# A change to a kernel

A Trainium2 kernel in raw Bass. Each change is traced through the code before it is run; then its result is given, and at the end why.

## The inputs

The reference program's inputs, by name, type and shape:

~~~text
L0_attn_x: float32 [4, 1024, 128]
L0_attn_Wz0: float32 [128, 128]
L0_attn_bz0: float32 [128]
L0_attn_Wh0: float32 [128, 128]
L0_attn_bh0: float32 [128]
L0_attn_Wz1: float32 [128, 128]
L0_attn_bz1: float32 [128]
L0_attn_Wh1: float32 [128, 128]
L0_attn_bh1: float32 [128]
L0_ffn_slot_init: float32 [64, 128]
L0_ffn_w1: float32 [256, 64]
L0_ffn_b1: float32 [64]
L0_ffn_w2: float32 [64, 64]
L0_ffn_b2: float32 [64]
L0_ffn_tau: float32 [1]
L0_ffn_Wih: float32 [384, 128]
L0_ffn_Whh: float32 [384, 128]
L0_ffn_bih: float32 [384]
L0_ffn_bhh: float32 [384]
L0_ffn_wq: float32 [128, 32]
L0_ffn_bq: float32 [32]
L0_ffn_wk: float32 [128, 32]
L0_ffn_bk: float32 [32]
L0_ffn_wv: float32 [128, 128]
L0_ffn_bv: float32 [128]
L0_ffn_ln_g: float32 [128]
L0_ffn_ln_b: float32 [128]
L0_ffn_wvp: float32 [128, 128]
L0_ffn_bvp: float32 [128]
L0_ffn_wo: float32 [128, 128]
L0_ffn_bo: float32 [128]
L1_attn_Wq: float32 [128, 128]
L1_attn_bq: float32 [128]
L1_attn_Wk: float32 [128, 128]
L1_attn_bk: float32 [128]
L1_attn_Wv: float32 [128, 128]
L1_attn_bv: float32 [128]
L1_attn_Wo: float32 [128, 128]
L1_attn_bo: float32 [128]
L1_attn_sample_idx: int32 [35]
L1_ffn_gate_w: float32 [2, 128]
L1_ffn_w1: float32 [2, 128, 512]
L1_ffn_b1: float32 [2, 512]
L1_ffn_w2: float32 [2, 512, 128]
L1_ffn_b2: float32 [2, 128]
L1_ffn_sw1: float32 [128, 512]
L1_ffn_sb1: float32 [512]
L1_ffn_sw2: float32 [512, 128]
L1_ffn_sb2: float32 [128]
L2_attn_Wq: float32 [128, 1024]
L2_attn_bq: float32 [1024]
L2_attn_Wk: float32 [128, 1024]
L2_attn_bk: float32 [1024]
L2_attn_Wv: float32 [128, 1024]
L2_attn_bv: float32 [1024]
L2_attn_Wo: float32 [1024, 128]
L2_attn_bo: float32 [128]
L2_ffn_router_w: float32 [8, 128]
L2_ffn_w13: float32 [8, 128, 512]
L2_ffn_w2: float32 [8, 256, 128]
L3_attn_norm_w: float32 [128]
L3_attn_skip_w: float32 [256, 128]
L3_attn_in_w: float32 [256, 128]
L3_attn_conv_w: float32 [256, 1, 4]
L3_attn_conv_b: float32 [256]
L3_attn_wd1: float32 [64, 256]
L3_attn_wd2: float32 [256, 64]
L3_attn_wd2_b: float32 [256]
L3_attn_wb: float32 [16, 256]
L3_attn_wc: float32 [16, 256]
L3_attn_A_log: float32 [256, 16]
L3_attn_W_D: float32 [256]
L3_attn_out_w: float32 [128, 256]
L3_ffn_Wr: float32 [128, 8]
L3_ffn_br: float32 [8]
L3_ffn_W1: float32 [8, 128, 512]
L3_ffn_b1: float32 [8, 512]
L3_ffn_W2: float32 [8, 512, 128]
L3_ffn_b2: float32 [8, 128]
~~~

## The kernel

This version passes the check below. Parts that the changes do not touch are left out, as marked.

~~~python
import numpy as np
import concourse.bass as bass
from concourse import mybir
from contextlib import ExitStack
F32 = mybir.dt.float32
FR = mybir.dt.float32r
I32 = mybir.dt.int32
ALU = mybir.AluOpType
ACT = mybir.ActivationFunctionType
AX = mybir.AxisListType.X
FILL = -3.0e38
NB, L, D = 4, 1024, 128
T = NB * L
NT = T // 128
CH = 512
NCH = T // CH
GROUPS = [
# ... lines 18 to 38 left out
LAST = 8
def place():
    off, at, spans = 0, {}, []
# ... lines 42 to 65 left out
class Sig:
    def __init__(self, lent, keys):
        self.sem, first = lent
        self.keys, self.n = list(keys), 0
        self.place = {k: first + j + 1 for j, k in enumerate(self.keys)}
        assert len(self.place) == len(self.keys), "an event twice"
        lent[1] += len(self.keys)
    def __call__(self, key):
        assert self.keys[self.n] == key, (self.keys[self.n], key)
        self.n += 1
        return self.sem, 1
    def at(self, key):
        return self.sem, self.place[key]
# ... lines 79 to 81 left out
    def wait_ge(self, sem, n):
        if n > self.passed.get(id(sem), 0):
            self.eng.wait_ge(sem, n)
            self.passed[id(sem)] = n
class Arena:
    def __init__(self, mem, memr, size, at=0):
        self.mem, self.memr, self.size, self.o = mem, memr, size, at
    def __call__(self, cols, rows=128, dt=F32):
        assert self.o + cols <= self.size, ("arena", self.o + cols, self.size)
        v = (self.memr if dt == FR else self.mem)[0:rows, self.o:self.o + cols]
        self.o += cols
        return v.bitcast(dt) if dt == I32 else v
def g3(ap, n):
    return ap.rearrange("p (n k) -> p n k", n=n)
def spread(ap, k):
    return ap.unsqueeze(2).to_broadcast([ap.shape[0], ap.shape[1], k])
def ch(ap, i, k=CH):
    return ap[:, i * k:(i + 1) * k]
def tile(ap, i):
    return ap[:, i * 128:(i + 1) * 128]
# ... lines 102 to 108 left out
def build(nc, wp, xT_d, sidx_d, cs_d, vecs_d, out_d):
    at, spans, WN = place()
    ctx = ExitStack()
    lone = lambda n: ctx.enter_context(nc.semaphore(n))
    sem = Semaphores(lone)
    s_w = [lone(f"s_w{i}") for i in range(len(GROUPS))]
# ... lines 115 to 120 left out
    rows_d = nc.dram_tensor("rows", (NCH, 32, CH), F32).ap()
    base = (nc.sbuf_base + 63) // 64 * 64
    SMN = 512
    TN = (nc.sbuf_usable_end - base) // 4 - WN - 2 * T - SMN - 64
    mem = {}
    for name, n in (("W", WN), ("XT", T), ("XK", T), ("SM", SMN), ("TMP", TN)):
        mem[name] = nc.alloc_sbuf_tensor_at(name, [128, n], F32, offset=base)
# ... lines 128 to 130 left out
    W = mem["W"]
    XT, XK, SM = mem["XT"][:, :], mem["XK"][:, :], mem["SM"][:, :]
    PSALL = nc.alloc_psum_tensor("ps", [128, 4096], F32)[:, :]
    PS = [PSALL[:, i * 512:(i + 1) * 512] for i in range(8)]
    def w(name):
        r, o, c = at[name]
        return W[0:r, o:o + c]
    arena = lambda: Arena(mem["TMP"], mem["TMPr"], TN)
    arena_xk = lambda: Arena(mem["XK"], mem["XKr"], T)
# ... lines 140 to 146 left out
    turn = lambda out, x, ident: nc.tensor.transpose(out, x, ident)
# ... lines 148 to 151 left out
    acopy = lambda o, a: nc.scalar.copy(o, a)
    copy = lambda o, a: nc.vector.tensor_copy(o, a)
    tt = lambda o, a, b, op: nc.vector.tensor_tensor(o, a, b, op)
# ... lines 155 to 157 left out
    gtt = lambda o, a, b, op: nc.gpsimd.tensor_tensor(o, a, b, op)
    minus = lambda o, a, h: tt(o, a, h.bitcast(F32), ALU.subtract)
# ... lines 160 to 173 left out
        def pool(e):
            nc.gpsimd.drain().then_inc(s_fence, 1)
            e.wait_ge(s_fence, 4 * n)
        return dict(pe=pe, dve=dve, act=scalar, pool=pool, n=n)
    XP = 4096 + 256
    xh_all, xl_all = mem["TMPr"][:, XP:XP + T], mem["TMPr"][:, XP + T:XP + 2 * T]
    LN_SRC = lambda k: XK if k == 5 else XT
    LN_ROUTE = {5: ("rwT", 3)}
    LN_ALONE = [k for k in (1, 2, 3, 4, 5, 8) if k <= LAST]
    ln_plans = {}
    for k in LN_ALONE:
        p = ln_plans[k] = [("centre", (k, 0)), ("centre", (k, 1))]
        for i in range(NCH):
            if i + 2 < NCH:
                p.append(("centre", (k, i + 2)))
            p.append(("norm", (k, i)))
# ... lines 190 to 193 left out
            if k in LN_ROUTE and i > 1:
                p.append(("route", (k, i - 2)))
        if k < 8:
            p.append(("back", (k, 7)))
        if k in LN_ROUTE:
            p += [("route", (k, 6)), ("route", (k, 7))]
    ln_all = [x for k in LN_ALONE for x in ln_plans[k]]
    ln_cen = Sig(sem("ln_centred"), of(ln_all, "centre"))
    ln_sq = Sig(sem("ln_squares"), of(ln_all, "norm"))
    ln_sd = Sig(sem("ln_deviation"), of(ln_all, "norm"))
    ln_rs = Sig(sem("ln_reciprocal"), of(ln_all, "norm"))
    ln_xk = Sig(sem("ln_normed"), of(ln_all, "norm"))
# ... lines 206 to 210 left out
    ln_lg = Sig(sem("ln_logits"), of(ln_all, "route"))
    def layernorm(k):
        ar = arena()
        junk = [ar(512) for _ in range(2)]
        ss, rs, sd = SM[:, 0:32], SM[:, 32:64], SM[:, 480:512]
        src, plan = LN_SRC(k), ln_plans[k]
        last, routed = k == 8 or k == LAST, k in LN_ROUTE
        if last:
            plan = [(s, a) for s, a in plan if s in ("centre", "norm")]
        pc, pt = PS[0:4], PS[4:7]
        q4 = lambda ap, i: ap[:, 4 * i:4 * i + 4]
        def pe(e):
            for step, (_, i) in plan:
# ... lines 224 to 229 left out
                elif step == "back":
# ... lines 231 to 233 left out
                    for j in range(4):
                        r = turn(tile(pt[i % 3], j), tile(XK, 4 * i + j), w("ident"))
                    r.then_inc(*ln_tr((k, i)))
                elif step == "route":
                    name, g = LN_ROUTE[k]
                    e.wait_ge(*ln_xa.at((k, i)))
                    e.wait_ge(s_w[g], 16)
                    for c in range(4 * i, 4 * i + 4):
                        r = mm(PS[7][:, c * 8:c * 8 + 8], tile(XT, c), w(name))
# ... lines 243 to 248 stand in the diff
                    for j in range(4):
                        c = 4 * i + j
# ... lines 251 to 254 left out
                elif step == "back" and routed:
                    e.wait_ge(*ln_tr.at((k, i)))
                    acopy(ch(XT, i), pt[i % 3]).then_inc(*ln_xa((k, i)))
        def dve(e):
            for step, (_, i) in plan:
                if step == "norm":
# ... lines 261 to 263 left out
                    tt(g3(ch(XK, i), 4), g3(pc[i % 4], 4), spread(q4(rs, i), 128), ALU.mult).then_inc(*ln_xk((k, i)))
                elif step == "back" and routed:
                    x, h, l = ch(XT, i), ch(xh_all, i), ch(xl_all, i)
                    e.wait_ge(*ln_xa.at((k, i)))
                    copy(h, x).then_inc(*ln_xh((k, i)))
                    e.wait_ge(*ln_xh.at((k, i)))
                    minus(l, x, h).then_inc(*ln_xl((k, i)))
                elif step == "back":
                    e.wait_ge(*ln_tr.at((k, i)))
                    copy(ch(XT, i), pt[i % 3]).then_inc(*ln_xv((k, i)))
        def sync(e):
            if last:
                for i in range(NCH):
# ... lines 277 to 283 stand in the diff
        Ba, Bz, Bs, Bg, Bh = ([ar(512) for _ in range(3)] for _ in range(5))
        nb, bh5 = SM[:, 64:66], SM[:, 66:68]
# ... lines 286 to 298 left out
        before = lambda p, n: seq[p - n]
        def pe(e):
            e.wait_ge(s_w[0], 16)
            for p, (l, i) in enumerate(seq):
# ... lines 303 to 306 left out
                if p >= 4:
                    e.wait_ge(*sg.at(before(p, 4)))
                    e.wait_ge(*gg.at(before(p, 4)))
# ... lines 310 to 312 left out
        def scalar(e):
            e.wait_ge(s_w[0], 16)
            e.wait_ge(*bias.at("bh5"))
            for p, (l, i) in enumerate(seq):
                pz, ph = PS[2 * (p % 4)], PS[2 * (p % 4) + 1]
                e.wait_ge(*zh.at((l, i)))
                if p >= 3:
                    e.wait_ge(*hs.at(before(p, 3)))
# ... lines 321 to 323 left out
        def dve(e):
            nc.vector.memset(eps, 1e-5).then_inc(s_eps, 1)
            nc.vector.memset(power, -0.5).then_inc(s_eps, 1)
            e.wait_ge(s_w[0], 16)
# ... lines 328 to 330 left out
            for p, (l, i) in enumerate(seq):
                a, z, s, g = Ba[p % 3], Bz[p % 3], Bs[p % 3], Bg[p % 3]
                e.wait_ge(*sg.at((l, i)))
                if p >= 3:
                    e.wait_ge(*hs.at(before(p, 3)))
# ... lines 336 to 341 left out
                if l == 0:
                    h = ch(H1, i)
                    first = H1[:, i * 512 - 1:i * 512] if i % 2 else 0.5
                else:
                    h = Bh[i % 3]
                    first = Bh[(i - 1) % 3][:, 511:512] if i % 2 else 0.5
# ... lines 348 to 350 left out
        def pool(e):
            for i in range(NCH):
                e.wait_ge(*hs.at((1, i)))
                gtt(ch(XT, i), ch(XT, i), Bh[i % 3], ALU.add).then_inc(*added(i))
        return dict(pe=pe, dve=dve, act=scalar, pool=pool)
    def stage2():
        ar = arena()
# ... lines 358 to 375 left out
        ident = w("ident")
# ... lines 377 to 388 left out
        top, sub, ex, rep, neq, kept = (Sig(sem("s2_" + n), range(NCH)) for n in ("top8", "shifted", "exp", "replaced", "taken", "kept"))
# ... lines 390 to 515 left out
        def dve(e):
# ... lines 517 to 583 left out
            s3, p3 = g3(sc, 4), g3(PS[2][0:64, 0:256], 4)
# ... lines 585 to 612 left out
        def pool(e):
            for i in range(NCH):
                e.wait_ge(*ex.at(i))
                e.wait_ge(*neq.at(i))
                gtt(c4(E, i), c4(E, i), c4(R, i), ALU.mult).then_inc(*kept(i))
        return dict(pe=pe, dve=dve, act=scalar, pool=pool)
    def stage3():
        ar = arena()
        NU = 560
        hm, hmT, ident, ones = w("hm"), w("hmT"), w("ident"), w("ones")
# ... lines 623 to 634 left out
        ar.o = mark
# ... lines 636 to 702 left out
        plan_b1, plan_b2, plan = [], [], []
        kv0 = keys_values(0)
        for _ in range(4):
# ... lines 706 to 764 left out
        def bank_free(e, s, a):
            before = bank3[s, a][1]
# ... lines 767 to 851 left out
        def unit_pe(e, step, u):
            b, j = divmod(u, 5)
            if step == "score":
# ... lines 855 to 858 left out
                kh, kl = KTs[b % 2]
# ... lines 860 to 960 left out
        def side_dve(e, step, a):
# ... lines 962 to 974 left out
            elif step == "hot":
# ... lines 976 to 978 left out
                k, before = hot_of[step, a]
# ... lines 980 to 996 left out
            elif step == "uhot":
                b, i, j = a
                k, before = hot_of[step, a]
# ... lines 1000 to 1107 left out
        def pool(e):
            nc.gpsimd.dma_start(sidx, sidx_d.partition_broadcast(128)).then_inc(s_idx, 16)
            for step, a in plan_b1 + plan_b2:
                side_pool(e, step, a)
            fence_a["pool"](e)
            for step, a in plan:
                side_pool(e, step, a)
        fence_a = fence()
        return dict(pe=pe, dve=dve, act=scalar, pool=pool)
    def stage4():
        ar, ax = arena(), arena_xk()
# ... lines 1119 to 1131 left out
        plan, second, pend = [("x", 0), ("choose", 0)], [], []
# ... lines 1133 to 1158 left out
        high, low = Sig(sem("s4_high"), order), Sig(sem("s4_low"), order)
# ... lines 1160 to 1252 left out
        def pool(e):
            for step, a in plan:
                if step == "choose":
                    xl, (h0x, l0x, h1x, l1x) = xb[a % 2][1], mb[a % 2]
                    e.wait_ge(*ch_mask.at(a))
                    e.wait_ge(*x_low.at(a))
                    if a >= 2:
                        e.wait_ge(*up_pe.at((a - 2, 7)))
                    gtt(l1x, xl.bitcast(F32), mask, ALU.mult).then_inc(*l1(a))
                    e.wait_ge(*l1.at(a))
                    gtt(l0x, xl.bitcast(F32), l1x.bitcast(F32), ALU.subtract).then_inc(*l0(a))
        return dict(pe=pe, dve=dve, act=scalar, pool=pool)
    def stage5():
        ar = arena()
# ... lines 1267 to 1275 left out
        co, ident = w("coss"), w("ident")
# ... lines 1277 to 1307 left out
        plan = [("weights", 0), ("x", (0, 0)), ("x", (0, 1))]
# ... lines 1309 to 1346 left out
        st = of(plan, "state")
# ... lines 1348 to 1356 left out
        def bank_free(e, s, a):
            before = bank2[s, a][1]
# ... lines 1359 to 1452 left out
        def scalar(e):
            e.wait_ge(s_w[3], 16)
            for step, a in plan:
# ... lines 1456 to 1461 left out
                elif step == "query" and a[1] < 2:
# ... lines 1463 to 1467 left out
                    for r in (0, 64):
                        last = act(q[r:r + 64, :], p[r0:r0 + 64, :], ACT.Relu, bias=bb[r0:r0 + 64, :])
# ... lines 1470 to 1477 left out
                elif step == "state":
                    k, before = sbuf_of[a]
# ... lines 1480 to 1489 left out
        def dve(e):
# ... lines 1491 to 1494 left out
            for step, a in plan:
# ... lines 1496 to 1512 left out
                elif step == "query" and a[1] > 1:
# ... lines 1514 to 1518 left out
                    for r in (0, 64):
                        last = ts(q[r:r + 64, :], p[r0:r0 + 64, :], bb[r0:r0 + 64, :], 0.0, ALU.add, ALU.max)
                    last.then_inc(*q_dve(a))
                elif step == "value":
# ... lines 1523 to 1527 left out
                    tt(v5(sets[m % 2][4])[:, c, :, 0:64], g3(bank(step, a)[:, 256:512], 4), g3(bvr[:, o:o + 256], 4), ALU.add).then_inc(*v_dve(a))
# ... lines 1529 to 1533 left out
                elif step == "out":
# ... lines 1535 to 1543 left out
                    tt(g3(ch(Ok, c, 256), 4), o4[:, :, 0:64], spread(dn, 64), ALU.mult).then_inc(*o_out(a))
                elif step == "oturn":
                    m, h = a
                    e.wait_ge(*t_act.at(a))
                    minus(ch(OT[1], h), PS[7], ch(OT[0], h)).then_inc(*t_dve(a))
# ... lines 1549 to 1557 left out
                elif step == "wo":
# ... lines 1559 to 1561 left out
                    copy(Wo[0], x).then_inc(*wo_dve((a, "high")))
                    e.wait_ge(*wo_dve.at((a, "high")))
                    minus(Wo[1], x, Wo[0]).then_inc(*wo_dve((a, "low")))
        def pool(e):
            e.wait_ge(s_cs, 16)
            for step, a in plan:
                if step == "query":
                    m, h = a
                    i = its[m][2]
                    Qr, Qe = sets[m % 2][0:2]
                    e.wait_ge(*(q_act if h < 2 else q_dve).at(a))
                    set_free(e, m)
                    gtt(ch(Qe, h), ch(Qr, h), ch(CS, i), ALU.mult).then_inc(*q_pool(a))
        def sync(e):
            e.wait_ge(s_fence, 4 * begun)
            nc.sync.dma_start(CS, cs_d).then_inc(s_cs, 16)
            nc.sync.dma_start(bvr, vecs_d[1:2, :].partition_broadcast(128)).then_inc(s_bv, 16)
        begun = fences[0]
# ... lines 1580 to 1592 stand in the diff
        def down(a):
            _, e, i, c = a
            if c == (nd - 1 if e == 0 else 0):
                plan.append(("gate", (k, e, i)))
            plan.append(("down", a))
        for e in range(8):
            for i in range(NCH):
                for c in range(nd):
                    a = (k, e, i, c)
                    plan.append(("up", a))
                    second.append(a)
                    if len(second) > 1:
# ... lines 1605 to 1614 stand in the diff
                            plan.append(("split", (k, i + 2)))
                    if len(pend) > ahead - 1:
                        down(pend.pop(0))
                    if e == 1 and i == 0 and c == 0:
                        plan.append(("row", (k, NCH - 1)))
                if i == 1 and e + 1 < 8:
                    plan.append(("weights", (k, e + 1)))
# ... lines 1622 to 1626 left out
    moe_plans = {k: moe_plan(k) for k in MOE if k <= LAST}
    moe_all = [x for k in moe_plans for x in moe_plans[k]]
    moe_on = [k for k in MOE if k <= LAST]
# ... lines 1630 to 1642 stand in the diff
    mo_up = Sig(sem("moe_up"), mo_ups)
    mo_up2 = Sig(sem("moe_up_second"), [a for a in mo_ups if a[0] == 6])
    mo_silu = Sig(sem("moe_silu"), [a for a in mo_ups if a[0] == 6])
# ... lines 1646 to 1651 left out
    mo_nb = Sig(sem("moe_bias_negated"), ("nb",))
    mo_down = Sig(sem("moe_down"), of(moe_all, "down"))
    gates = of(moe_all, "gate")
# ... lines 1655 to 1671 stand in the diff
            pairs = [(PS[1], PS[2]), (PS[3], PS[4]), (PS[5], PS[6])]
            po, rb, rt = [PS[7]], None, ax
        else:
# ... lines 1675 to 1682 stand in the diff
            kh, kl = wb[x % 2]
            e.wait_ge(s_w[g], 16)
            if x >= 2:
                e.wait_ge(*mo_down.at((k, x - 2, NCH - 1, nd - 1)))
            u, d = up_w[:, x * nu * 128:(x + 1) * nu * 128], dn_w[:, x * nd * 128:(x + 1) * nd * 128]
            copy(kh[:, 0:nu * 128], u)
            copy(kh[:, nu * 128:], d).then_inc(*me_w((k, x, "high")))
            e.wait_ge(*me_w.at((k, x, "high")))
            minus(kl[:, 0:nu * 128], u, kh[:, 0:nu * 128])
            minus(kl[:, nu * 128:], d, kh[:, nu * 128:]).then_inc(*me_w((k, x, "low")))
        def front(e):
            at_ = lambda name: mr_dve.at((k, name))
            sig = lambda name: mr_dve((k, name))
            nc.vector.memset(pr, FILL)
            if k == 6:
                nc.vector.memset(rp, FILL).then_inc(*sig("fill"))
                e.wait_ge(*ln_lg.at((5, 7)))
                copy(LG, PS[7][:, 0:256]).then_inc(*sig("logits"))
            else:
                nc.vector.memset(g3(msk, 8)[:, :, 1:8], 1.0)
                nc.vector.memset(g3(msk, 8)[:, :, 0:1], 0.0).then_inc(*sig("fill"))
                tt(l3, l3, w("brr").unsqueeze(1).to_broadcast([128, NT, 8]), ALU.add).then_inc(*sig("logits"))
            e.wait_ge(*at_("logits"))
# ... lines 1706 to 1711 stand in the diff
            nc.vector.reciprocal(s, s).then_inc(*sig("reciprocal"))
            e.wait_ge(*at_("reciprocal"))
            e.wait_ge(*at_("fill"))
            tt(p3, l3, spread(s, 8), ALU.mult).then_inc(*sig("probs"))
# ... lines 1716 to 1722 stand in the diff
                    e.wait_ge(*mr_dve.at((k, b - 1, BATCH[k][2].split()[-1])))
                for c in range(8):
                    last = nc.vector.max(V8[:, c * 8:c * 8 + 8], pb[:, c, :])
                last.then_inc(*sig("top"))
                e.wait_ge(*at_("top"))
                if k == 6:
                    stt(sb2, v3[:, :, 0], 1e-6, v3[:, :, 1], ALU.add, ALU.add).then_inc(*sig("pair"))
                    e.wait_ge(*at_("pair"))
                    nc.vector.reciprocal(sb2, sb2).then_inc(*sig("pair_reciprocal"))
                    copy(g3(rp, 8)[:, :, 0:2], v3[:, :, 0:2]).then_inc(*sig("first"))
                else:
                    nc.vector.tensor_tensor_scan(cum, msk, V8, 0.0, ALU.mult, ALU.add).then_inc(*sig("cum"))
                    e.wait_ge(*at_("cum"))
                    ts(cum, cum, 0.8, None, ALU.is_lt).then_inc(*sig("below"))
                    e.wait_ge(*at_("below"))
                    nc.vector.memset(c3[:, :, 0:1], 1.0).then_inc(*sig("always"))
                    e.wait_ge(*at_("always"))
                    tt(rp, V8, cum, ALU.mult).then_inc(*sig("kept_probs"))
            elif r == 1:
                if k == 6:
                    e.wait_ge(*at_("first"))
                else:
                    e.wait_ge(*at_("kept_probs"))
                    ts(cum, cum, -FILL, FILL, ALU.mult, ALU.add).then_inc(*sig("fill"))
                    e.wait_ge(*at_("fill"))
                    tt(rp, rp, cum, ALU.add).then_inc(*sig("kept_or_fill"))
                    e.wait_ge(*at_("kept_or_fill"))
                for c in range(8):
                    last = nc.vector.match_replace(R[:, c * 16:c * 16 + 16], rp[:, c * 8:c * 8 + 8],
                                                   pr[:, (8 * b + c) * 16:(8 * b + c) * 16 + 16], FILL)
                last.then_inc(*sig("replaced"))
            else:
                e.wait_ge(*at_("replaced"))
                tt(wk, r3, pb, ALU.not_equal).then_inc(*sig("taken"))
                e.wait_ge(*at_("taken"))
                tt(wk, wk, pb, ALU.mult).then_inc(*sig("kept"))
# ... lines 1759 to 1764 stand in the diff
        plan = moe_plans[k]
        order, gorder = of(plan, "up"), of(plan, "gate")
        nth, gth = {a: j for j, a in enumerate(order)}, {a: j for j, a in enumerate(gorder)}
# ... lines 1768 to 1771 left out
        bank0 = turns([(s, a) for s, a in plan if s in ("gate", "row")], 1)
        low = lambda a: (mo_lpool if k == 6 and odd(a) else mo_ldve).at(a)
        nB1 = SM[:, 340:372]
        unit = lambda a: slice(4 * a[1] + a[3], 4 * a[1] + a[3] + 1)
# ... lines 1776 to 1782 stand in the diff
                    i = a[1]
# ... lines 1784 to 1803 stand in the diff
                            e.wait_ge(*mo_prod.at(back(a, 3)))
                        pg, pu = pairs[nth[a] % 3]
                        mm3(pg, (tile(wh, c), tile(wl, c)), xs).then_inc(*mo_up(a))
                        mm3(pu, (tile(wh, 2 + c), tile(wl, 2 + c)), xs).then_inc(*mo_up2(a))
                    else:
                        if nth[a] >= 5:
                            e.wait_ge(*low(back(a, 5)))
                        mm3(ups[nth[a] % 5], (tile(wh, c), tile(wl, c)), xs).then_inc(*mo_up(a))
                elif step == "down":
                    _, x, i, c = a
                    wh, wl = wb[x % 2]
                    q = gth[k, x, i]
                    e.wait_ge(*low(a))
                    if k == 6:
                        e.wait_ge(*mr_dve.at((k, "logits")))
                    if c == 0 and q >= len(po):
                        e.wait_ge(*mg_out.at(gback((k, x, i), len(po))))
                    mm3(po[q % len(po)], (tile(wh, nu + c), tile(wl, nu + c)), hb[nth[a] % NH], c == 0, c == nd - 1).then_inc(*mo_down(a))
        def scalar(e):
            for step, a in plan:
                if step == "split":
                    acopy(ch(xh_all, a[1]), ch(XT, a[1])).then_inc(*m8_xh(a[1]))
                elif step == "front":
                    e.wait_ge(*mr_dve.at((k, "shifted")))
# ... lines 1828 to 1835 stand in the diff
                        e.wait_ge(*mg_out.at(gback(a, 2)))
                    acopy(gb[gth[a] % 2], PS[0]).then_inc(*mg_act(a))
# ... lines 1838 to 1847 left out
                elif step == "parts" and k == 6:
# ... lines 1849 to 1851 left out
                    acopy(hb[nth[a] % NH][0], fb[nth[a] % 3]).then_inc(*mo_high(a))
                elif step == "parts" and a[3] < 3:
                    e.wait_ge(*mo_high.at(a))
                    e.wait_ge(*mo_nb.at("nb"))
                    if nth[a] >= 4:
                        e.wait_ge(*low(back(a, 4)))
                    act(rb[nth[a] % 4], hb[nth[a] % NH][0].bitcast(F32), ACT.Identity, bias=nB1[:, unit(a)]).then_inc(*mo_qact(a))
# ... lines 1859 to 1865 stand in the diff
            for step, a in plan:
                if step == "front":
# ... lines 1868 to 1877 stand in the diff
                    if nth[a] >= 3:
                        e.wait_ge(*low(back(a, 3)))
                    tt(fb[nth[a] % 3], pairs[nth[a] % 3][1], sb[nth[a] % 2], ALU.mult).then_inc(*mo_prod(a))
                elif step == "parts" and k == 8:
                    if a[3] == 3:
                        e.wait_ge(*mo_high.at(a))
                        if nth[a] >= 4:
                            e.wait_ge(*low(back(a, 4)))
# ... lines 1886 to 1889 left out
                    stt(hb[nth[a] % NH][1], ups[nth[a] % 5], nB1[:, unit(a)], rb[nth[a] % 4], ALU.max, ALU.subtract).then_inc(*mo_ldve(a))
                elif step == "parts" and not odd(a):
                    h, l = hb[nth[a] % NH]
                    e.wait_ge(*mo_high.at(a))
                    minus(l, fb[nth[a] % 3], h).then_inc(*mo_ldve(a))
                elif step == "down" and a[3] == nd - 1:
# ... lines 1896 to 1899 left out
                    e.wait_ge(*mg_act.at(g))
# ... lines 1901 to 1904 left out
                    else:
                        stt(v, o, B2[:, x:x + 1], gt, ALU.add, ALU.mult).then_inc(*mg_out(g))
# ... lines 1907 to 1921 stand in the diff
                    gtt(l, fb[nth[a] % 3], h.bitcast(F32), ALU.subtract).then_inc(*mo_lpool(a))
                elif step == "down" and a[3] == nd - 1:
                    _, x, i, c = a
                    g, y = (k, x, i), ch(XT, i)
                    e.wait_ge(*mg_out.at(g))
                    if x:
                        e.wait_ge(*mg_add.at((k, x - 1, i)))
                    gtt(y, y, vb[gth[g] % 2], ALU.add).then_inc(*mg_add(g))
        return dict(pe=pe, dve=dve, act=scalar, pool=pool)
    def stage6():
        return moe_stage(6)
    Wtap = w("w13")[:, 0:1024]
    def scan_stage():
# ... lines 1935 to 1941 stand in the diff
        Bb, Ub, Hb, Cb = ([ar(512) for _ in range(n)] for n in (4, 6, 4, 4))
        Cr = [ar(512) for _ in range(2)]
        pC, pn, Ab, Yp, pr = PS[1], PS[2], (PS[0], PS[3], PS[4]), PS[5:7], PS[7]
        skT, cb = w("skT"), SM[:, 328:330]
        Bw = [ar(512, 32), ar(512, 32)]
        BCs = [ar(512, 64, FR), ar(512, 64, FR)]
        s2 = ar(32, 64, FR)
# ... lines 1949 to 1954 left out
        def prepare(i):
            yield [("open", (i, 0))]
            yield [("gate", (i, 0)), ("conv", (i, 0))]
            yield [("conv_out", (i, 0))]
            yield [("shut", (i, 0)), ("open", (i, 1))]
            yield [("gate", (i, 1)), ("conv", (i, 1))]
# ... lines 1961 to 1968 left out
        NORM = {6: ("centre", "square", "root", "norm", "back", "rows", "back2", "rows2"),
                7: ("centre", "square", "root", "norm", "back", "rows", "logits")}
# ... lines 1971 to 1977 stand in the diff
        nxt = None
        for g in range(-2, GN + 1):
# ... lines 1980 to 1995 left out
            if nxt is not None and g % 16 != 0:
                plan += next(nxt, [])
            i, j = divmod(g, 16)
            if 1 <= i < NCH and 2 <= j < 9:
                plan.append(norm(7, i - 1)[j - 2])
            if g >= 0 and i + 2 < NCH and j >= 9:
                plan += norm(6, i + 2)[j - 9:j - 8] if j < 15 else norm(6, i + 2)[6:8]
        plan.append(("result", NCH - 1))
        plan += norm(7, NCH - 1)
# ... lines 2005 to 2020 left out
        read = lambda g, x: (hc_pool if by_pool(g) else hc_dve).at((g, x))
        c_act = Sig(sem("s7_carried"), [(g, e) for g, e in GE if g // 16 % 2 == 0])
        n_cen, n_sq, n_x = (Sig(sem("s7_norm_" + n), of(plan, p)) for n, p in (("centred", "centre"), ("squares", "square"), ("normed", "norm")))
        n_va, n_rt, n_tr = (Sig(sem("s7_norm_" + n), of(plan, p)) for n, p in (("variance", "root"), ("root", "root"), ("turned", "back")))
        n_xa, n_tr2, n_xk = (Sig(sem("s7_norm_" + n), of(plan, p)) for n, p in (("rows", "rows"), ("turned2", "back2"), ("rows2", "rows2")))
# ... lines 2026 to 2035 left out
        before = turns(takers, 1)
        let_go = {"skip": gt_dve, "conv": ev_act, "rank": rk_dve, "bc": bc_dve, "delta": ab_act, "output": res_dve}
        bank = lambda s, a: pr
        def bank_free(e, s, a):
            last = before[s, a][1]
# ... lines 2041 to 2045 left out
        def pe(e):
            e.wait_ge(s_w[5], 16)
            for step, a in plan:
                if step == "centre":
                    n, i = a
                    last = norm_let_go[a]
# ... lines 2052 to 2063 left out
                        r = turn(tile(pn, j), tile(x, j), w("ident"))
# ... lines 2065 to 2077 left out
                        r = turn(tile(pn, j), tile(x, j), w("ident"))
# ... lines 2079 to 2112 left out
                elif step == "read" and not by_pool(a):
# ... lines 2114 to 2119 left out
                    mm(pC, s2[:, 16 + n:17 + n].to_broadcast([64, 128]), BC).then_inc(*c_pe(a))
                elif step == "tail":
                    i, n = divmod(a, 16)
                    for x in range(2):
# ... lines 2124 to 2126 left out
                        mm(Yp[x], w("ident"), Cb[(2 * a + x) % 4], n == 0, n == 15).then_inc(*y_pe((a, x)))
# ... lines 2128 to 2133 left out
        def carry(e, g, x):
            if g >= 0 and g // 16 % 2 == 0:
                j = x * 16 + g % 16
                e.wait_ge(*h_dve.at((g, x)))
                acopy(car[:, j:j + 1], Hb[(2 * g + x) % 4][:, 511:512]).then_inc(*c_act((g, x)))
        def scalar(e):
            e.wait_ge(s_w[5], 16)
            act(negA, w("Alog"), ACT.Exp).then_inc(*s_aexp("A"))
            e.wait_ge(*const.at("A"))
            for step, a in plan:
# ... lines 2144 to 2151 left out
                elif step == "norm":
# ... lines 2153 to 2160 left out
                elif step == "rows":
                    e.wait_ge(*n_tr.at(a))
                    acopy(ch(XT, a[1]), pn).then_inc(*n_xa(a))
                elif step == "logits":
# ... lines 2165 to 2170 stand in the diff
                elif step == "open":
                    i, x = a
                    sk = ch(sets[i % 2][0], x)
# ... lines 2174 to 2176 left out
                elif step == "conv_out":
# ... lines 2178 to 2180 left out
                    act(ch(sets[i % 2][1], x), pr, ACT.Tanh, scale=0.5, bias=cb[:, x:x + 1]).then_inc(*xt_act(a))
                    if i:
                        e.wait_ge(*dl_dve.at(i - 1))
                    act(ch(ev, x), pr, ACT.Identity, scale=0.5, bias=cb[:, x:x + 1]).then_inc(*ev_act(a))
# ... lines 2185 to 2194 left out
                elif step == "bc_out":
# ... lines 2196 to 2198 left out
                    acopy(Bw[a % 2], bank("bc", a)[0:32, :]).then_inc(*raw_act(a))
# ... lines 2200 to 2209 left out
        def dve(e):
            ts(cb, w("convb"), 0.5, None, ALU.mult).then_inc(*const("bias"))
            copy(s2, w("ss2")).then_inc(*const("select"))
# ... lines 2213 to 2215 left out
            tt(g3(Wtap, 4), g3(Wtap, 4), w("inT").unsqueeze(1).to_broadcast([128, 4, 256]), ALU.mult).then_inc(*taps("taps"))
            for step, a in plan:
                if step == "gate":
# ... lines 2219 to 2227 left out
                elif step == "rank_out":
# ... lines 2229 to 2231 left out
                    copy(d1, bank("rank", a)[0:64, :]).then_inc(*rk_dve(a))
                elif step == "bc_out":
# ... lines 2234 to 2236 left out
                    copy(BC[0:32, :], p[0:32, :]).then_inc(*bh_dve(a))
                    e.wait_ge(*bh_dve.at(a))
                    e.wait_ge(*raw_act.at(a))
                    minus(BC[32:64, :], p[0:32, :], BC[0:32, :]).then_inc(*bc_dve(a))
# ... lines 2241 to 2250 left out
                elif step == "body":
                    i, n = divmod(a, 16)
                    for x in range(2):
                        q, j = 2 * a + x, x * 16 + n
                        first = 0.0 if i % 2 == 0 else car[:, j:j + 1]
# ... lines 2256 to 2263 left out
                        nc.vector.tensor_tensor_scan(Hb[q % 4], Ab[q % 3], Ub[q % 6], first, ALU.mult, ALU.add).then_inc(*h_dve((a, x)))
# ... lines 2265 to 2286 left out
        def pool(e):
            e.wait_ge(s_eps, 2)
            for step, a in plan:
                if step == "root":
                    n, i = a
                    r = root(i) if n == 6 else root(i)[:, 0:4]
                    e.wait_ge(*n_sq.at(a))
                    if n == 6:
                        nc.gpsimd.tensor_scalar(r[:, 4:8], q4(ss, i), 1 + 1e-5, 1e-10, ALU.mult, ALU.add)
# ... lines 2296 to 2301 stand in the diff
                    gtt(dx, dl, xs, ALU.mult).then_inc(*dx_pool(a))
                elif step == "head":
                    i, n = divmod(a, 16)
                    dx = sets[i % 2][3]
                    e.wait_ge(s_row_in[a % 4], 16 * (a // 4 + 1))
                    e.wait_ge(*dx_pool.at(i))
                    for x in range(2):
                        q = 2 * a + x
                        if q >= 6:
                            e.wait_ge(*h_dve.at(GE[q - 6]))
                        gtt(Ub[q % 6], ch(dx, x), Bb[a % 4], ALU.mult).then_inc(*u_pool((a, x)))
                elif step == "body" and by_pool(a):
                    k = pool_turn[a]
                    e.wait_ge(s_row_c[k % 2], 16 * (k // 2 + 1))
                    for x in range(2):
                        q = 2 * a + x
                        e.wait_ge(*h_dve.at((a, x)))
                        if a >= 2:
                            e.wait_ge(*y_pe.at((a - 2, x)))
                        gtt(Cb[q % 4], Cr[k % 2], Hb[q % 4], ALU.mult).then_inc(*hc_pool((a, x)))
        def sync(e):
            e.wait_ge(*me_w.at((6, 7, "low")))
# ... lines 2324 to 2339 left out
        return dict(pe=pe, dve=dve, act=scalar, pool=pool, sync=sync)
# ... lines 2341 to 2348 left out
    weights = lambda g: nc.sync.dma_start(W[:, spans[g][0]:spans[g][1]], wp[:, src[g]:src[g] + spans[g][1] - spans[g][0]])
    def late_weights(n):
        def sync(e):
            e.wait_ge(s_fence, 4 * n)
            for g in (1, 2, 3):
                e.wait_ge(s_w[g], 16)
            weights(LATE).then_inc(s_w[LATE], 16)
# ... lines 2356 to 2359 left out
    for k in range(1, LAST + 1):
        s = stages[k - 1]()
        for part in (s if isinstance(s, list) else [s]):
# ... lines 2363 to 2372 left out
        for part in parts:
# ... lines 2374 to 2378 left out
        for part in parts:
# ... lines 2380 to 2384 left out
        for part in parts:
# ... lines 2386 to 2390 left out
        for part in parts:
# ... lines 2392 to 2401 left out
        for part in parts:
# ... lines 2403 to 2505 left out
~~~

## The check

Each version is built for the chip and then run in the instruction-level simulator with its race detector on. The run must end, and the outputs must be finite and agree with the reference within bounds. A version can fail by a data race, a semaphore race, a deadlock, NaN or inf, wrong values, a read of memory that it has not written, or a refusal by the build. The simulator fills memory that was never written with NaN and refuses most reads of bytes that still belong to an earlier tile.

## Change 1, to the kernel above

~~~diff
--- before.py
+++ after.py
@@ -243,6 +243,8 @@
                     r.then_inc(*ln_lg((k, i)))
         def scalar(e):
             e.wait_ge(s_eps, 1)
+            if k == 5:
+                first_weights_high(e, 6)
             for step, (_, i) in plan:
                 if step == "norm":
                     e.wait_ge(*ln_cen.at((k, i)))
@@ -277,7 +279,10 @@
                     e.wait_ge(*ln_xk.at((k, i)))
                     nc.sync.dma_start(out_d.rearrange("b (n p) d -> p (b n) d", p=128)[:, 4 * i:4 * i + 4, :],
                                       g3(ch(XK, i), 4)).then_inc(s_out, 16)
-        return dict(pe=pe, dve=dve, act=scalar, sync=sync)
+        def pool(e):
+            if k == 5:
+                first_weights_low(e, 6)
+        return dict(pe=pe, dve=dve, act=scalar, pool=pool, sync=sync)
     def stage1():
         ar = arena()
         H1 = ar(T)
@@ -1580,13 +1585,15 @@
         return dict(pe=pe, dve=dve, act=scalar, pool=pool, sync=sync)
     MOE = {6: dict(nu=4, nd=2, ahead=3, g=4), 8: dict(nu=4, nd=4, ahead=4, g=6)}
     FRONT = "logits max shifted sum reciprocal probs".split()
-    BATCH = {6: ("top pair pair_reciprocal first", "replaced", "taken kept scaled"),
-             8: ("top cum below always kept_probs", "fill kept_or_fill replaced", "taken kept")}
+    BATCH = {6: ("top pair pair_reciprocal first", "replaced", "taken kept scaled high low"),
+             8: ("top cum below always kept_probs", "fill kept_or_fill replaced", "taken kept high low")}
     LG = mem["TMP"][:, TN - 256:TN]
+    first_w = {6: (768, w("w13")[:, 0:512], w("w2e")[:, 0:256]), 8: (1024, w("W1")[:, 0:512], w("W2")[:, 0:512])}
+    first_wb = {k: [mem["TMPr"][:, TN - 256 - j * n:TN - 256 - (j - 1) * n] for j in (2, 1)] for k, (n, u, d) in first_w.items()}
     def moe_plan(k):
         nd, ahead = MOE[k]["nd"], MOE[k]["ahead"]
         plan, second, pend = [], [], []
-        part = {6: (0, 1, 1), 8: (0, 1, 2)}[k]
+        part, start = {6: (0, 1, 1), 8: (0, 1, 2)}[k], {6: (2, 2, 2), 8: (2, 3, 4)}[k]
         if k == 8:
             plan += [("split", (k, 0)), ("split", (k, 1))]
         plan.append(("front", k))
@@ -1605,10 +1612,13 @@
                         pend.append(second.pop(0))
                         plan.append(("parts", pend[-1]))
                     if e == 0:
-                        b = 0 if i == 0 else (i + 1) // 2 if i % 2 else None
-                        if b is not None and b < 4:
-                            plan += [("route", (k, b, r)) for r in range(3) if part[r] == c]
-                        j = i * nd + c - (nd + 1)
+                        u = i * nd + c
+                        if u == 1:
+                            plan.append(("probs", k))
+                        plan += [("route", (k, 0, r)) for r in range(3) if start[r] == u]
+                        if i and i % 2 == 0:
+                            plan += [("route", (k, i // 2, r)) for r in range(3) if part[r] == c]
+                        j = u - (nd + 1)
                         if j >= 0 and j % nd == 0:
                             plan.append(("row", (k, j // nd)))
                         if k == 8 and c == 1 and i + 2 < NCH:
@@ -1630,13 +1640,16 @@
     mr_keys = []
     for st, a in moe_all:
         if st == "front":
-            mr_keys += [(a, "fill")] + [(a, n) for n in FRONT]
+            mr_keys += [(a, n) for n in ["fill"] + FRONT[:3]]
+        elif st == "probs":
+            mr_keys += [(a, n) for n in FRONT[3:]]
         elif st == "route":
             mr_keys += [(a[0], a[1], n) for n in BATCH[a[0]][a[2]].split()]
     mr_dve = Sig(sem("moe_route"), mr_keys)
     mr_act = Sig(sem("moe_route_exp"), moe_on)
     mr_zero = Sig(sem("moe_rows_zeroed"), moe_on)
-    me_w = Sig(sem("moe_weights"), [(k, e, s) for k in moe_on for e in range(8) for s in ("high", "low")])
+    me_w = Sig(sem("moe_weights"), [(k, e, s) for k in moe_on for e in range(1, 8) for s in ("high", "low")])
+    mf_high, mf_low = (Sig(sem("moe_first_weights_" + n), moe_on) for n in ("high", "low"))
     me_sel = Sig(sem("moe_select"), moe_on)
     odd = lambda a: a[3] % 2 == 1
     mo_ups = of(moe_all, "up")
@@ -1655,17 +1668,29 @@
     mg_pe, mg_act = (Sig(sem("moe_gate_" + n), gates) for n in ("pe", "act"))
     mg_out, mg_add = (Sig(sem("moe_" + n), gates) for n in ("gated", "added"))
     rows = of(moe_all, "row")
-    mw_pe, mw_act, mw_dve = (Sig(sem("moe_row_" + n), rows) for n in ("pe", "high", "low"))
+    mw_pe, mw_act = (Sig(sem("moe_row_" + n), rows) for n in ("pe", "act"))
     m8_xh, m8_xl = Sig(sem("moe_x_high"), range(NCH)), Sig(sem("moe_x_low"), range(NCH))
     sem.keep()
+    def first_weights_high(e, k):
+        n, u, d = first_w[k]
+        kh = first_wb[k][0]
+        e.wait_ge(s_w[MOE[k]["g"]], 16)
+        acopy(kh[:, 0:512], u)
+        acopy(kh[:, 512:], d).then_inc(*mf_high(k))
+    def first_weights_low(e, k):
+        n, u, d = first_w[k]
+        kh, kl = first_wb[k]
+        e.wait_ge(*mf_high.at(k))
+        gtt(kl[:, 0:512], u, kh[:, 0:512].bitcast(F32), ALU.subtract)
+        gtt(kl[:, 512:], d, kh[:, 512:].bitcast(F32), ALU.subtract).then_inc(*mf_low(k))
     def moe_stage(k):
         nu, nd, ahead, g = (MOE[k][n] for n in ("nu", "nd", "ahead", "g"))
         nw = nu + nd
-        ar, ax = Arena(mem["TMP"], mem["TMPr"], TN - 256), arena_xk()
-        WT, WK = ar(T, 40, FR), ar(256)
-        assert ar.o == XP
+        ar, ax = Arena(mem["TMP"], mem["TMPr"], TN - 256 - 2 * first_w[k][0]), arena_xk()
+        WT, WK = ar(T, 40, FR), ar(64)
+        ar.o = XP
         ar.o += 2 * T
-        wb = [(ar(nw * 128, dt=FR), ar(nw * 128, dt=FR)) for _ in range(2)]
+        wb = [first_wb[k], (ar(nw * 128, dt=FR), ar(nw * 128, dt=FR))]
         s8 = ar(8, 40, FR)
         if k == 6:
             sb, fb = [ar(512) for _ in range(2)], [ar(512) for _ in range(3)]
@@ -1675,8 +1700,11 @@
             rb, rt = [ax(512) for _ in range(4)], ar
             ups, po = PS[1:6], PS[6:8]
         pr, V8, R, rp, cum, msk = rt(NT * 16), rt(64), rt(128), rt(64), rt(64), rt(64)
+        wko = rt.o
+        WKR = [rt(320, dt=FR) for _ in range(2)]
+        WKF = [rt.mem[:, wko + 320 * j:wko + 320 * j + 320] for j in range(2)]
         m, s, s2 = SM[:, 96:128], SM[:, 128:160], SM[:, 160:192]
-        l3, p3, w3 = g3(LG, NT), g3(pr, NT)[:, :, 0:8], g3(WK, NT)
+        l3, p3, wk = g3(LG, NT), g3(pr, NT)[:, :, 0:8], g3(WK, 8)
         v3, r3, c3 = g3(V8, 8), g3(R, 8)[:, :, 0:8], g3(cum, 8)
         up_w, dn_w = (w(n) for n in (("w13", "w2e") if k == 6 else ("W1", "W2")))
         def weights(e, x):
@@ -1706,6 +1734,9 @@
             nc.vector.tensor_reduce(m, l3, AX, ALU.max).then_inc(*sig("max"))
             e.wait_ge(*at_("max"))
             tt(l3, l3, spread(m, 8), ALU.subtract).then_inc(*sig("shifted"))
+        def probs(e):
+            at_ = lambda name: mr_dve.at((k, name))
+            sig = lambda name: mr_dve((k, name))
             e.wait_ge(*mr_act.at(k))
             nc.vector.tensor_reduce(s, l3, AX, ALU.add).then_inc(*sig("sum"))
             e.wait_ge(*at_("sum"))
@@ -1716,7 +1747,7 @@
         def route(e, b, r):
             at_ = lambda name: mr_dve.at((k, b, name))
             sig = lambda name: mr_dve((k, b, name))
-            wk, pb, sb2 = w3[:, 8 * b:8 * b + 8, :], p3[:, 8 * b:8 * b + 8, :], s2[:, 8 * b:8 * b + 8]
+            pb, sb2 = p3[:, 8 * b:8 * b + 8, :], s2[:, 8 * b:8 * b + 8]
             if r == 0:
                 e.wait_ge(*mr_dve.at((k, "probs")))
                 if b:
@@ -1759,6 +1790,14 @@
                 if k == 6:
                     e.wait_ge(*at_("kept"))
                     tt(wk, wk, spread(sb2, 8), ALU.mult).then_inc(*sig("scaled"))
+                high, low = g3(WKR[b % 2], 8)[:, :, 0:8], g3(WKR[b % 2], 8)[:, :, 32:40]
+                e.wait_ge(*at_("scaled" if k == 6 else "kept"))
+                e.wait_ge(*mr_zero.at(k))
+                if b >= 2:
+                    e.wait_ge(*mw_pe.at((k, 2 * b - 3)))
+                copy(high, wk).then_inc(*sig("high"))
+                e.wait_ge(*at_("high"))
+                tt(low, wk, g3(WKF[b % 2], 8)[:, :, 0:8], ALU.subtract).then_inc(*sig("low"))
         hb = [(ar(512, dt=FR), ar(512, dt=FR)) for _ in range(ahead + 2)]
         gb = [ax(512) for _ in range(2)]
         vb = [ax(512) for _ in range(2)]
@@ -1776,7 +1815,7 @@
         def bank0_free(e, s, a):
             before = bank0[s, a][1]
             if before is not None:
-                e.wait_ge(*(mg_act if before[0] == "gate" else mw_dve).at(before[1]))
+                e.wait_ge(*(mg_act if before[0] == "gate" else mw_act).at(before[1]))
         def pe(e):
             for step, a in plan:
                 if step == "row":
@@ -1784,20 +1823,20 @@
                     bank0_free(e, step, a)
                     e.wait_ge(*mr_dve.at((k, i // 2, BATCH[k][2].split()[-1])))
                     for j in range(4):
-                        c = 4 * i + j
-                        r = turn(tile(PS[0][0:8, :], j), WK[:, c * 8:c * 8 + 8], w("ident"))
+                        c = 4 * (i % 2) + j
+                        r = turn(tile(PS[0][0:40, :], j), WKF[i // 2 % 2][:, c * 40:c * 40 + 40], w("ident"))
                     r.then_inc(*mw_pe(a))
                 elif step == "gate":
                     _, x, i = a
                     bank0_free(e, step, a)
-                    e.wait_ge(*mw_dve.at((k, i)))
+                    e.wait_ge(*mw_act.at((k, i)))
                     e.wait_ge(*me_sel.at(k))
                     mm(PS[0], s8[:, x:x + 1].to_broadcast([40, 128]), ch(WT, i)[0:40, :]).then_inc(*mg_pe(a))
                 elif step == "up":
                     _, x, i, c = a
                     wh, wl = wb[x % 2]
                     xs = (ch(xh_all, i), ch(xl_all, i))
-                    e.wait_ge(*me_w.at((k, x, "low")))
+                    e.wait_ge(*(me_w.at((k, x, "low")) if x else mf_low.at(k)))
                     e.wait_ge(*(ln_xl.at((5, i)) if k == 6 else m8_xl.at(i)))
                     if k == 6:
                         if nth[a] >= 3:
@@ -1828,8 +1867,7 @@
                     act(LG, LG, ACT.Exp).then_inc(*mr_act(k))
                 elif step == "row":
                     e.wait_ge(*mw_pe.at(a))
-                    e.wait_ge(*mr_zero.at(k))
-                    acopy(ch(WT, a[1])[0:8, :], PS[0][0:8, :]).then_inc(*mw_act(a))
+                    acopy(ch(WT, a[1])[0:40, :], PS[0][0:40, :]).then_inc(*mw_act(a))
                 elif step == "gate":
                     e.wait_ge(*mg_pe.at(a))
                     if gth[a] >= 2:
@@ -1859,7 +1897,6 @@
         def dve(e):
             e.wait_ge(s_w[7], 16)
             copy(s8, w("sel16r")).then_inc(*me_sel(k))
-            weights(e, 0)
             if k == 8:
                 ts(nB1, B1, -1.0, None, ALU.mult).then_inc(*mo_nb("nb"))
                 e.wait_ge(*mo_nb.at("nb"))
@@ -1868,10 +1905,8 @@
                     front(e)
                 elif step == "route":
                     route(e, a[1], a[2])
-                elif step == "row":
-                    x = ch(WT, a[1])
-                    e.wait_ge(*mw_act.at(a))
-                    minus(x[32:40, :], PS[0][0:8, :], x[0:8, :]).then_inc(*mw_dve(a))
+                elif step == "probs":
+                    probs(e)
                 elif step == "up" and k == 6:
                     e.wait_ge(*mo_silu.at(a))
                     e.wait_ge(*mo_up2.at(a))
@@ -1907,15 +1942,14 @@
                 elif step == "weights":
                     weights(e, a[1])
         def pool(e):
-            if k == 6:
-                nc.gpsimd.memset(WT.bitcast(F32), 0.0).then_inc(*mr_zero(k))
+            for x in WKF:
+                last = nc.gpsimd.memset(x, 0.0)
+            last.then_inc(*mr_zero(k))
             for step, a in plan:
                 if step == "split":
                     i = a[1]
                     e.wait_ge(*m8_xh.at(i))
                     gtt(ch(xl_all, i), ch(XT, i), ch(xh_all, i).bitcast(F32), ALU.subtract).then_inc(*m8_xl(i))
-                    if i == 1:
-                        nc.gpsimd.memset(WT.bitcast(F32), 0.0).then_inc(*mr_zero(k))
                 elif step == "parts" and k == 6 and odd(a):
                     h, l = hb[nth[a] % NH]
                     e.wait_ge(*mo_high.at(a))
@@ -1935,7 +1969,7 @@
         negA, car, ss = SM[:, 244:276], SM[:, 276:308], SM[:, 0:32]
         root = lambda i: SM[:, 372 + 8 * i:380 + 8 * i]
         q4 = lambda ap, i: ap[:, 4 * i:4 * i + 4]
-        ar = Arena(mem["TMP"], mem["TMPr"], TN - 256)
+        ar = Arena(mem["TMP"], mem["TMPr"], TN - 256 - 2 * first_w[8][0])
         sets = [tuple(ar(1024) for _ in range(4)) for _ in range(2)]
         ev = ar(1024)
         d1 = ar(512, 64)
@@ -1971,7 +2005,7 @@
         norm = lambda n, i: [(s, (n, i)) for s in NORM[n]]
         turning = {i: ((i + 1) % NCH, (i + 2) % NCH) for i in range(NCH)}
         turning[6], turning[7] = (7, 2), (5, 3)
-        plan = norm(6, 0)
+        plan = norm(6, 0) + [("weights", 8)]
         for j, y in enumerate(prepare(0)):
             plan += y
             plan += norm(6, 1)[j:j + 1]
@@ -2165,6 +2199,8 @@
                     i = a[1]
                     e.wait_ge(*n_lg.at(a))
                     acopy(LG[:, 32 * i:32 * i + 32], pn[:, 0:32]).then_inc(*n_lgs(a))
+                elif step == "weights":
+                    first_weights_high(e, 8)
                 elif step == "rows2":
                     e.wait_ge(*n_tr2.at(a))
                     act(ch(XK, a[1]), pn, ACT.Copy, scale=w("normw")).then_inc(*n_xk(a))
@@ -2296,6 +2332,8 @@
                     nc.gpsimd.tensor_scalar(r[:, 0:4], q4(ss, i), 1e-5, None, ALU.add).then_inc(*n_va(a))
                     e.wait_ge(*n_va.at(a))
                     gtt(r, r, power if n == 6 else power[:, 0:4], ALU.pow).then_inc(*n_rt(a))
+                elif step == "weights":
+                    first_weights_low(e, 8)
                 elif step == "dx":
                     sk, xs, dl, dx = sets[a % 2]
                     e.wait_ge(*dl_dve.at(a))
~~~

### Trace

1. Hunks in order.
- LN scalar, and a new LN pool: for k == 5, expert 0's split weights for stage 6 are made in TMP's top columns.
- BATCH, `first_w`, `first_wb`, `start`: route keys gain high and low; new TMP slices.
- Plan: new `probs` step, later route 0.
- Signals: `me_w` starts at expert 1; `mf_high`, `mf_low` are new; `mw_dve` goes.
- `moe_stage` arenas: `WK` 64 columns, `wb[0]` is `first_wb`, `WKR`/`WKF` are new.
- `front` is split; `route` writes high and low.
- Row step: 40-row transposes to PS[0], one ACT copy to `WT`.
- DVE drops `weights(e, 0)`; Pool clears `WKF` instead of `WT`.
- Scan: smaller arena, a `("weights", 8)` step on ACT and Pool.

2. Slices of `first_wb`. For k = 6, n = 768: j = 2 gives TN-1792 to TN-1024, and j = 1 gives TN-1024 to TN-256. `LG` starts at TN-256. Stage 6's arena ends at TN-256-1536 = TN-1792. For k = 8, n = 1024, both the scan and stage 8 arenas end at TN-2304, where the first slice begins. Widths are 512+256 and 512+512, matching `u` and `d`. No overlap inside those stages.

3. Who writes `wb[0]` before the first read? ACT does two copies and increments `mf_high`; Pool waits for it, subtracts and increments `mf_low`. PE waits `mf_low.at(k)` for x = 0. Operands are SBUF only, legal for GpSimd, which the Trainium skill bars from PSUM alone. At x = 2 DVE rewrites `wb[0]` after `mo_down.at((k, 0, NCH - 1, nd - 1))`; PE had already waited `mf_low`, so Pool's write is ordered too. Expert 1 uses `wb[1]`; its keys begin the new `me_w` list.

4. Does a reload of `w13` overtake the ACT and Pool reads? Scan's sync waits `me_w.at((6, 7, "low"))`, which follows `mo_down` of expert 5, which PE issues after waiting `mf_low(6)`. Closed.

5. Route order, k = 6 (nd = 2). Key order: front gives fill, logits, max, shifted; probs gives sum, reciprocal, probs. DVE takes front, up 0, up 1, parts 0, probs at u = 1, route 0 at u = 2 in all three parts. ACT issues the exp in its front before any later step, so `mr_act` does not depend on probs. Route b (b >= 1) runs at u = 4b and 4b+1. Row r is at u = 3+2r: row 0 at 3, row 2 at 7 after route 1 at 5, row 6 at 15, and row 7 in the e == 1 append. Gate i comes with down of unit 2i+1 at u = 2i+4, after row i at 2i+3.

6. Route order, k = 8 (nd = 4). Route 0 is at u = 2, 3, 4 and row 0 at u = 5. Route 1 is at 8, 9, 10 and row 2 at 13. Route 3 ends at 26; rows 6 and 7 follow at 29 and in the e == 1 append. No key is consumed out of the order in which `mr_keys` is built.

7. Could `WKR` be overwritten while PE reads it? Batch b uses slot b % 2. Batch 2 waits `mw_pe.at((k, 1))`, batch 3 waits row 3; row 2b-3 is the last row of batch b-2. For k = 6, row 1 is at u = 5 and batch 2's copy at u = 9, so there is no cycle. For k = 8 they are u = 9 and u = 18. The single `wk` is protected by `route` with r == 0 waiting for the previous batch's last key, now `low`.

8. Contents of the 40 rows. `WKF` is 8 groups of 40: high at 0:8, low at 32:40, zeros elsewhere by Pool's memset, which DVE awaits through `mr_zero`. PE waits the batch's `low`. Tile c = 4*(i % 2)+j takes columns c*40 to c*40+40: row 0 ends at 160 and row 1 at 320. PS[0][0:40] is then fully written, and ACT fills all 40 rows of `WT`, so the removed `WT` memset leaves no NaN. High and low are already in float32r, so the last rounding leaves them alone. Bank 0 is released by `mw_act`, its only reader now.

9. Space in XK. k = 6: 512+64+128+64*3 = 896, plus 640, plus gb 1024, vb 1024 = 3584 of 4096. k = 8: rb 2048 + gb 1024 + vb 1024 = 4096, exactly full, since its route buffers lie in TMP. `WT` and `WK` end at 4160, below XP = 4352. The TMP total cannot be formed because WN is not printed; stage 8's own need including the top slices grows only by 640 columns, but scan loses 2048.

10. Pool now clears `WKF` in XK at the start of stage 6. Could PE still be transposing XK in LN 5? The stage boundary lines are left out. The printed evidence is that Pool's old `WT` memset covered TMP columns 0 to 4096 with no wait, over LN's `junk` at 0 to 1024; in a passing kernel Pool must be ordered there behind some of LN 5. A wait only on the squares would not cover all of XK. The explicit `ln_lg` and `ln_xl` waits in stage 6 keep this doubt partly open.

11. Do removed waits matter? `weights(e, 0)` held DVE behind `s_w[g]`. In stage 8 DVE then reads `B1` and `brr`; ACT has waited `s_w[6]` in scan. Stage 8 reads `LG` without waiting `n_lgs`, so the passing code has an ordering from scan to stage 8, which carries this as well.

12. Could the earlier ACT waits hang? ACT waits `s_w[4]` before LN 5 and `s_w[6]` after `norm(6, 0)` in scan. If sync issued those loads after progress of the same stage, ACT would block. Apart from `late_weights`, the issue lines are left out; nothing printed makes such a cycle.

13. Within a stage, the printed accesses traced above have their waits; across the stage boundaries some rest on lines left out. The riskiest new access is Pool's `WKF` memset in XK, closed as far as shown by the ordering that the old `WT` memset already needed. Next are the moved `s_w` waits. The forecast is a pass, with some weight on a race or a hang at the unprinted boundaries.

Verdict before the run: it passes the check (chance of passing: 70 in 100).

### Result

The version read memory that it had not written, or went out of bounds.

~~~text
RuntimeError: Attempt to read data for sbuf tensor XK_52 (id: 9) accessed memory that's potentially conflicting with
  - XKr_53 (line 129, 
~~~

## Trying a fix

The message, cut after "line 129, ", reports a read through `XK_52` on bytes that conflict with its alias `XKr_53`. In stage 6 `rt` is `ax`, so `WKR` is cut from `XKr`, while `WKF` takes the same columns by `rt.mem`, which is `XK`. Pool clears `WKF`; DVE then writes `high` through `WKR`, and the next `tt(low, wk, g3(WKF...)...)` reads it through `WKF`. The likely faulting read is this one. The change's `WKF = [rt.mem...]` sets it off; waits cannot cure it. The rounded write of `high` and its float32 read need one tensor; the old `WT.bitcast(F32)` and `kh[...].bitcast(F32)` keep to one. Deriving `WKF` from `WKR` mends every use, including stage 8's same slip between `TMP` and `TMPr`.

~~~diff
--- before.py
+++ after.py
@@ -1701,7 +1701,6 @@
             ups, po = PS[1:6], PS[6:8]
         pr, V8, R, rp, cum, msk = rt(NT * 16), rt(64), rt(128), rt(64), rt(64), rt(64)
-        wko = rt.o
         WKR = [rt(320, dt=FR) for _ in range(2)]
-        WKF = [rt.mem[:, wko + 320 * j:wko + 320 * j + 320] for j in range(2)]
+        WKF = [x.bitcast(F32) for x in WKR]
         m, s, s2 = SM[:, 96:128], SM[:, 128:160], SM[:, 160:192]
         l3, p3, wk = g3(LG, NT), g3(pr, NT)[:, :, 0:8], g3(WK, 8)
~~~

Clear, high, low, subtract and transpose now all name `XKr` in stage 6 and `TMPr` in stage 8, so no read crosses the alias. Columns, counts and waits stay the same, and the bitcast form already serves memsets and subtractions here. A transpose of such a view is new among the printed lines, though its dtype is plain float32. The remaining risk is a second fault that this one hid: Pool's unguarded memset at an unprinted stage boundary, or the moved weight waits. A pass is more likely. Chance of passing: 77 in 100.

The patched version passed the check.

The run confirms that one tensor name per range passes, in stage 6 and in stage 8's same line; it was not run on a chip. Which read faulted is not in the printed part of the message; the patch moves all those through `WKF`. Columns, instructions and waits are unchanged, so the patch only quiets the check while the program does the same as before. It gives up no overlap and no part of the change. The forecast's doubts about the memset at the boundary and the moved weight waits rested on left-out lines; neither showed.

## Why change 1 failed

The rule comes from the message and the stated check: most reads must go through the tensor that last owned the bytes. Equal columns and a closed wait do not meet it.

Before the change the rows were safe from this. `WK` was one float32 tile of TMP, written and transposed under that name, and `WT` was float32r, cleared through `WT.bitcast(F32)`, which stays in the same tensor.

On a chip, nothing printed would be harmed: `e.wait_ge(*at_("high"))` orders the read behind the write, and the Trainium skill's SBUF page describes an operand as a start address with steps and counts, with no tensor name. A chip run is not run.

The trace in hindsight. Step 8 stopped short, though what it says of columns and waits holds. It traced "`WKF` is 8 groups of 40: high at 0:8, low at 32:40" by bytes and waits, and named the writers, but did not compare the tensor of the writes with that of the reads. The assumption was that an equal column range and a closed wait suffice.

The printed code showed otherwise. `Arena` returns `(self.memr if dt == FR else self.mem)`, while `rt.mem` names the other tensor. Printed neighbours that read or clear a float32r tile as F32 use a bitcast: `minus` with `h.bitcast(F32)`, the removed `WT.bitcast(F32)`, and `first_weights_low`.

Step 13 therefore chose the wrong riskiest access, the `WKF` memset in XK, and its forecast of a pass was wrong. The doubts in steps 10 and 12 concern lines whose order the patched version keeps, and it passes. The column sums in steps 2 and 9 and the route and row positions in steps 5 to 7 recount correctly.

To carry over. When a change gives one range of SBUF a second view, of another dtype or the same, check that each read goes through the tensor under which the bytes were last written; here that means a bitcast of the written view, not a slice of the aliasing tensor.
